# A change to a kernel

A Trainium2 kernel in raw Bass. Each change is traced through the code before it is run; then its result is given, and at the end why.

## The inputs

The reference program's inputs, by name, type and shape:

~~~text
x: float32 [12500, 64]
src: int32 [212500]
dst: int32 [212500]
edge_attr_32: float32 [212500, 32]
edge_type_200: int32 [212500]
L0_gnn_r: float32 [200, 64]
L0_gnn_W: float32 [64, 64]
L1_gnn_W1: float32 [64, 160]
L1_gnn_b1: float32 [64]
L1_gnn_W2: float32 [64, 64]
L1_gnn_b2: float32 [64]
L1_gnn_w_ih: float32 [192, 64]
L1_gnn_w_hh: float32 [192, 64]
L1_gnn_b_ih: float32 [192]
L1_gnn_b_hh: float32 [192]
L2_gnn_W1: float32 [64, 128]
L2_gnn_b1: float32 [128]
L2_gnn_W2: float32 [128, 64]
L2_gnn_b2: float32 [64]
L2_gnn_eps: float32 [1]
L3_gnn_W_l: float32 [64, 64]
L3_gnn_b_l: float32 [64]
L3_gnn_W_r: float32 [64, 64]
~~~

## The kernel

This version passes the check below. Parts that the changes do not touch are left out, as marked.

~~~python
from contextlib import ExitStack
import concourse.bass as bass
from concourse import mybir
ALU = mybir.AluOpType
ACT = mybir.ActivationFunctionType
AX_X = mybir.AxisListType.X
F32 = mybir.dt.float32
BF16 = mybir.dt.bfloat16
I32 = mybir.dt.int32
P = 128
N_NODES = 12500
N_EDGES = 212500
F = 64
EDGE_F = 32
HID = 128
J = 104
NP = J * P
JG = 4
GN = JG * P
GROUPS = J // JG
CHUNKS = 4
JC = J // CHUNKS
# ... lines 23 to 28 left out
EP = TILES * P
# ... lines 30 to 33 left out
EPS = 1e-5
# ... lines 35 to 38 left out
assert GROUPS % 2 == 0 and J % CHUNKS == 0 and PAD_NODE + P <= NP <= PACK * P and HALF <= P
def need(eng, sem, value):
    if not (isinstance(value, int) and value <= 0):
        eng.wait_ge(sem, value)
def first_then_loop(eng, n):
# ... lines 44 to 50 stand in the diff
            return c.enter_context(nc.sbuf_tensor(name, shape, dt))
        def psum(c, name, shape, dt=F32):
            return c.enter_context(nc.psum_tensor(name, shape, dt))
        def lasting_sem(name):
            return ctx.enter_context(nc.semaphore(name))
        stage_sems = []
        def sem(name):
            stage_sems.append(nc.alloc_semaphore(name=name))
            return stage_sems[-1]
# ... lines 60 to 66 left out
        h2_tab = nc.dram_tensor("h2_tab", [NP, F], F32).ap()
# ... lines 68 to 72 left out
        x_nm = sb(ctx, "x_nm", [P, J, F])
        h_nm = sb(ctx, "h_nm", [P, J, F])
        acc_t = sb(ctx, "acc_t", [P, NP])
# ... lines 76 to 81 left out
        rcnt = sb(ctx, "rcnt", [P, J])
# ... lines 83 to 86 left out
        ident = sb(ctx, "ident", [P, P])
        identb = sb(ctx, "identb", [P, P], BF16)
        iotab = sb(ctx, "iotab", [P, P], BF16)
        pidx = sb(ctx, "pidx", [P, 1])
        spare_row = sb(ctx, "spare_row", [P, 1])
        earlier = sb(ctx, "earlier", [P, P])
        zero_t = sb(ctx, "zero_t", [P, P])
# ... lines 94 to 102 stand in the diff
        b22_sb = sb(ctx, "b22_sb", [P, F])
        eps1 = sb(ctx, "eps1", [P, 1])
        wl3_sb = sb(ctx, "wl3_sb", [F, F])
        wr3_sb = sb(ctx, "wr3_sb", [F + 1, F])
        passed = lasting_sem("passed")
        def hold(eng, semaphore, value):
            if not (isinstance(value, int) and value <= 0):
                eng.wait_ge(semaphore, value)
                eng.sem_inc(passed, 1)
        slot_done = [[lasting_sem(f"slot_done{b}_{k}") for k in range(K)] for b in range(2)]
# ... lines 113 to 168 stand in the diff
        with ExitStack() as ph:
            norm = Norm(ph, 0, dinv)
            cols_i = sb(ph, "cols_i", [P, 2, TILES], I32)
            hi_b = sb(ph, "hi_b", [P, TILES], BF16)
            one_lo = sb(ph, "one_lo", [P, 2, P, K], BF16)
            one_hi = sb(ph, "one_hi", [P, 2, J, K], BF16)
            iota_k = sb(ph, "iota_k", [P, P, K], BF16)
# ... lines 176 to 182 stand in the diff
            rows = sb(ph, "rows", [1, 5, SUPERS])
            deg = sb(ph, "deg", [P, 3, J])
# ... lines 185 to 190 stand in the diff
            ranges_ready, ranges_turned, range_cols, ranges_spread = (
                sem("ranges_ready"), sem("ranges_turned"), sem("range_cols"), sem("ranges_spread"))
# ... lines 193 to 198 stand in the diff
                    sp.dma_start(cols_i[:, 0, :], src_cols).then_inc(ids_in, 16)
                    sp.dma_start(cols_i[:, 1, :], dst_cols).then_inc(ids_in, 16)
                    sp.dma_start(x_nm[:, :, :], by_node(x_in)).then_inc(x_loaded, 16)
                    sp.wait_ge(zeros_ready, 1)
                    for k in range(PARTS):
                        sp.dma_start(parts[k].rearrange("(p j) f -> p (j f)", p=P),
                                     acc_t[:, 0:(J + 1) * F]).then_inc(zeroed, 16)
# ... lines 206 to 208 left out
                def _(pool):
                    pool.iota(iota_i[:, :], [[1, P]], base=0, channel_multiplier=0).then_inc(iotas, 1)
                    pool.iota(pidx_i[:, :], [[1, 1]], base=0, channel_multiplier=1).then_inc(iotas, 1)
                    pool.memset(zero_b[:, :], 0.0).then_inc(zero_ready, 1)
                    pool.memset(zero_t[:, :], 0.0).then_inc(zero_ready, 1)
# ... lines 214 to 232 stand in the diff
                    def step(ins):
                        nonlocal n
                        n += 1
                        ins.then_inc(prep, 1)
# ... lines 237 to 242 left out
                    step(dve.tensor_copy(iota_k[:, :, :], iotab[:, :, None].to_broadcast([P, P, K])))
                    step(dve.tensor_scalar(ident[:, :], iotab[:, :], pidx[:, 0:1], None, ALU.is_equal))
                    step(dve.tensor_scalar(identb[:, :], iotab[:, :], pidx[:, 0:1], None, ALU.is_equal))
                    step(dve.tensor_scalar(earlier[:, :], iotab[:, :], pidx[:, 0:1], None, ALU.is_lt))
# ... lines 247 to 255 stand in the diff
                    step(dve.tensor_copy(dstf[:, 0:TILES], cols_i[:, 1, :]))
                    settled()
# ... lines 258 to 268 left out
                    dve.tensor_reduce(range_p[:, 0, :], by_step, AX_X, ALU.min).then_inc(ranges_ready, 1)
                    dve.tensor_reduce(range_p[:, 1, :], by_step, AX_X, ALU.max).then_inc(ranges_ready, 1)
# ... lines 271 to 331 left out
                def _(pe):
# ... lines 333 to 340 left out
                    pe.matmul(ps_deg[:, 0:J], identb[:, :], zero_b[:, 0:J], start=True, stop=False,
                              skip_group_check=True)
                    for i in first_then_loop(pe, HALF):
                        for b in range(2):
# ... lines 345 to 347 left out
                            for k in range(K):
                                last = pe.matmul(ps_deg[:, 0:J], one_lo[:, b, :, k], one_hi[:, b, :, k], start=False,
                                                 stop=False, skip_group_check=True)
                            last.then_inc(counted, 1)
                    pe.wait_ge(range_cols, 1)
                    for c in range(2):
                        for row, column in enumerate((0, 2, 3)):
                            last = pe.matmul(ps_b[:, row, c * P:c * P + HALF],
# ... lines 356 to 361 stand in the diff
        def window_parts(i, b, eng, table=meta):
            return window_parts_of(2 * i + b, eng, table)
        def before(eng, s):
            return eng.value_load(cumx[0:1, bass.ds(s, 1)], min_val=0, max_val=SUPERS * P)
        def further(eng, base, w):
            return nc.s_assert_within(base + (w + 1) * P, 0, BASE_MAX, skip_runtime_bounds_check_because=
                                      "windows end with the one that holds the greatest destination")
        end_stage()
        with ExitStack() as ph:
# ... lines 371 to 386 left out
            win_in = [sem(f"l0_win_in{b}") for b in range(2)]
            win_x, rel_f, rel_ready, dst_spread, src_spread = (
                sem(f"l0_{n}") for n in ("win_x", "rel_f", "rel_ready", "dst_spread", "src_spread"))
            hot_ready, same_ready, dup_ready, ndup_ready, small, at_ready = (
                sem(f"l0_{n}") for n in ("hot_ready", "same_ready", "dup_ready", "ndup_ready", "small", "at_ready"))
# ... lines 392 to 395 left out
            with nc.Block() as block:
# ... lines 397 to 469 left out
                def _(pe):
# ... lines 471 to 493 left out
                    for i in first_then_loop(pe, HALF):
                        for b in range(2):
# ... lines 496 to 521 left out
                            pe.matmul(ps_msg[:, b, K - 1, :], zero_t[:, :], u_win[:, b, :], start=False, stop=True,
                                      skip_group_check=True).then_inc(msg_done, 1)
# ... lines 524 to 560 left out
        with ExitStack() as ph:
# ... lines 562 to 570 left out
            HJ = J // 2
# ... lines 572 to 577 left out
                def _(sp):
                    for c in range(2):
                        for k in range(PARTS):
                            sp.dma_start(sums[k][:, c * HJ:(c + 1) * HJ, :],
                                         by_node(parts[k])[:, c * HJ:(c + 1) * HJ, :]).then_inc(part_in[k][c], 16)
                @block.gpsimd
                def _(pool):
                    for c in range(2):
                        for k in (2, 3):
                            pool.wait_ge(part_in[k][c], 16)
                        cc = slice(c * HJ, (c + 1) * HJ)
                        pool.tensor_tensor(sums[2][:, cc, :], sums[2][:, cc, :], sums[3][:, cc, :],
                                           ALU.add).then_inc(pairs_added, 1)
# ... lines 591 to 638 left out
                def _(act):
                    for i in first_then_loop(act, GROUPS // 2):
                        for b in range(2):
                            g = 2 * i + b
                            act.wait_ge(agg_turned, g + 1)
                            need(act, out_ready, g - 1)
                            nc.scalar.activation(agg_t[:, b, :, :], ps_at[:, b, 0:2, :], ACT.Copy).then_inc(agg_t_ready, 1)
            c3.close()
            norm = Norm(ph, 1, smalls_before=5 * CHUNKS)
            h_st = sb(ph, "h_st", [P, 2, JG, F])
            h_t = sb(ph, "h_t", [P, 2, 2, P])
            ab = sb(ph, "ab", [P, 2, 2, JG, F])
            ps_ht = psum(ph, "ps_ht", [P, 2, 4, P])
            ps_ab = psum(ph, "ps_ab", [P, 2, 2, 4 * F])
            staged, turned, turned_copied, ab_done, ab_copied = (
                sem(f"n1_{n}") for n in ("staged", "turned", "turned_copied", "ab_done", "ab_copied"))
# ... lines 655 to 668 left out
                def _(pool):
                    pool.wait_ge(normed, 2 * CHUNKS)
                    for i in first_then_loop(pool, GROUPS // 2):
                        for b in range(2):
                            g = 2 * i + b
                            hold(pool, turned, g - 1)
                            pool.tensor_copy(h_st[:, b, :, :], h_nm[:, bass.ds(g * JG, JG), :]).then_inc(staged, 1)
# ... lines 676 to 693 left out
                def _(act):
                    norm.activation(act)
                    for i in first_then_loop(act, GROUPS // 2):
                        for b in range(2):
                            g = 2 * i + b
                            act.wait_ge(turned, g + 1)
                            need(act, ab_done, g - 1)
                            nc.scalar.activation(h_t[:, b, :, :], ps_ht[:, b, 0:2, :], ACT.Copy).then_inc(turned_copied, 1)
# ... lines 702 to 730 left out
        with ExitStack() as ph:
# ... lines 732 to 749 left out
            iota_set, cleared, ones_ready, win_x, rel_f, rel_ready, dst_spread, hot_t_ready, hot_ready = (
# ... lines 751 to 754 left out
            pre_main, pre_done, pre_added, act_ready, seg_main, acc_done = (
                sem(f"l1_{n}") for n in ("pre_main", "pre_done", "pre_added", "act_ready", "seg_main", "acc_done"))
            with nc.Block() as block:
                @block.sync
                def _(sp):
                    for i in first_then_loop(sp, TURNS):
                        for r in range(RING):
# ... lines 762 to 767 left out
                            sp.dma_start(edge[:, r, :], edge_t[:, bass.ds(s * ST, ST)]).then_inc(edge_in[r], 16)
                            sp.dma_start(b_win[:, r, :], b_tab[bass.ds(base, P), :]).then_inc(win_in[r], 16)
                            with sp.If(more > 0):
                                seen = before(sp, s)
                                with sp.Fori(0, more) as w:
                                    hold(sp, pre_main, s + 1)
                                    hold(sp, prex_done, seen + w + 1)
                                    sp.dma_start(b_win[:, r, :],
                                                 b_tab[bass.ds(further(sp, base, w), P), :]).then_inc(win_x, 16)
                                    hold(sp, win_x, (seen + w + 1) * 16)
                @block.gpsimd
                def _(pool):
                    gather_rows(pool, idx, idx_in, a_tab, a_rows, landed, pre_added)
                @block.vector
                def _(dve):
                    def one_hots(b, offsets):
# ... lines 784 to 793 stand in the diff
                        dve.tensor_scalar(rel[:, b, :], dstf[:, bass.ds(s * K, K)], base_all[:, bass.ds(s, 1)], -1.0,
                                          ALU.subtract, ALU.max).then_inc(rel_f, 1)
                        dve.wait_ge(rel_f, s + 1)
                        dve.tensor_scalar(relb[:, b, :], rel[:, b, :], float(P), None, ALU.min).then_inc(rel_ready, 1)
                    def accumulate(b, s, base):
                        cols = acc_t[0:F + 1, bass.ds(base, P)]
                        need(dve, acc_done, s)
                        dve.wait_ge(seg_main, s + 1)
                        dve.tensor_tensor(cols, cols, ps_seg[0:F + 1, b, 0, :], ALU.add).then_inc(acc_done, 1)
# ... lines 803 to 865 left out
                def _(pe):
# ... lines 867 to 894 left out
                    for i in first_then_loop(pe, TURNS):
                        for r in range(RING):
# ... lines 897 to 932 left out
                            pe.matmul(ps_pre[:, b, K - 1, :], zero_t[:, :], b_win[:, r, :], start=False, stop=True,
                                      skip_group_check=True).then_inc(pre_done, 1)
# ... lines 935 to 938 left out
                def _(act):
                    act.wait_ge(ones_ready, 1)
                    for i in first_then_loop(act, TURNS):
                        for r in range(RING):
                            s = RING * i + r
                            b = r % 2
                            hold(act, pre_added, s + 1)
# ... lines 946 to 970 stand in the diff
                    sp.dma_start(cnt_tab.rearrange("(a j) p -> a (j p)", a=1), acc_t[F:F + 1, :]).then_inc(cnt_out, 16)
# ... lines 972 to 1085 stand in the diff
                rows_of = sb(ph, f"h_rows{layer}", [P, RING, K, F])
                rel = sb(ph, f"rel{layer}", [P, K])
                hot = sb(ph, f"hot{layer}", [P, 2, K, P])
                ps_seg = psum(ph, f"ps_seg{layer}", [P, 2, 4, P])
                ps_iota = psum(ph, f"ps_iota{layer}", [P, 4, P])
                idx_in = [sem(f"l{layer}_idx_in{r}") for r in range(RING)]
                landed = [sem(f"l{layer}_landed{r}") for r in range(RING)]
                cleared, iota_set, rel_ready, hot_ready, seg_main, seg_done, acc_done, segx_hot, segx_done = (
                    sem(f"l{layer}_{n}") for n in ("cleared", "iota_set", "rel_ready", "hot_ready", "seg_main",
                                                   "seg_done", "acc_done", "segx_hot", "segx_done"))
                with nc.Block() as block:
                    @block.sync
                    def _(sp):
                        load_indices(sp, idx, idx_in, landed)
                    @block.gpsimd
                    def _(pool):
                        gather_rows(pool, idx, idx_in, table, rows_of, landed, seg_done)
                    @block.vector
                    def _(dve):
# ... lines 1105 to 1108 left out
                        dve.memset(acc_t[0:F, :], 0.0).then_inc(cleared, 1)
                        dve.wait_ge(iota_set, 1)
                        dve.wait_ge(cleared, 1)
                        for i in first_then_loop(dve, TURNS):
                            for r in range(RING):
# ... lines 1114 to 1122 left out
                                cols = acc_t[0:F, bass.ds(base, P)]
# ... lines 1124 to 1165 left out
        with ExitStack() as ph:
            c6 = ExitStack()
            h_st = sb(c6, "h_st6", [P, 2, JG, F])
# ... lines 1169 to 1174 left out
            staged, turned, z_ready, hid_done, hid_ready, out_ready, upd_ready, x_done = (
                sem(f"n3_{n}") for n in ("staged", "turned", "z_ready", "hid_done", "hid_ready", "out_ready",
                                         "upd_ready", "x_done"))
            with nc.Block() as block:
                @block.gpsimd
                def _(pool):
                    for i in first_then_loop(pool, GROUPS // 2):
                        for b in range(2):
                            g = 2 * i + b
                            hold(pool, turned, g - 1)
                            pool.tensor_copy(h_st[:, b, :, :], h_nm[:, bass.ds(g * JG, JG), :]).then_inc(staged, 1)
                @block.tensor
                def _(pe):
                    def turn(b, g):
                        pe.wait_ge(staged, g + 1)
                        hold(pe, z_ready, g - 1)
                        for q in range(JG):
                            last = pe.transpose(ps_h[:, b, q * P:(q + 1) * P], h_st[:, b, q, :], ident[:, :])
                        last.then_inc(turned, 1)
# ... lines 1194 to 1220 left out
                def _(dve):
                    def finish(b, g):
                        cols = bass.ds(g * JG, JG)
                        dve.wait_ge(out_ready, g + 1)
                        dve.tensor_tensor(upd[:, b, :, :], ps_out[:, b, 0:JG, :],
                                          b22_sb[:, None, :].to_broadcast([P, JG, F]), ALU.add).then_inc(upd_ready, 1)
                        dve.wait_ge(upd_ready, g + 1)
                        dve.tensor_tensor(x_nm[:, cols, :], x_nm[:, cols, :], upd[:, b, :, :], ALU.add).then_inc(x_done, 1)
# ... lines 1229 to 1241 left out
            norm = Norm(ph, 3, smalls_before=13 * CHUNKS)
            with nc.Block() as block:
                @block.vector
                def _(dve):
                    norm.vector(dve)
                @block.scalar
                def _(act):
                    norm.activation(act)
                @block.sync
                def _(sp):
                    norm.store(sp, h3_tab, 2)
# ... lines 1253 to 1255 left out
        with ExitStack() as ph:
            h_st = sb(ph, "h_st7", [P, 2, JG, F])
            acc_st = sb(ph, "acc_st", [F, 2, GN])
            h_t = sb(ph, "h_t7", [F + 1, 2, GN])
# ... lines 1260 to 1263 left out
            ones_set, staged, acc_staged, turned, h_t_ready, l_done, r_done, meaned, summed, x_done, stored = (
                sem(f"n4_{n}") for n in ("ones_set", "staged", "acc_staged", "turned", "h_t_ready", "l_done", "r_done",
                                         "meaned", "summed", "x_done", "stored"))
            with nc.Block() as block:
# ... lines 1268 to 1300 left out
                def _(act):
                    for i in first_then_loop(act, GROUPS // 2):
                        for b in range(2):
                            g = 2 * i + b
                            act.wait_ge(turned, g + 1)
                            need(act, r_done, g - 1)
                            nc.scalar.activation(h_t[0:F, b, :], ps_h[:, b, :], ACT.Copy).then_inc(h_t_ready, 1)
                @block.vector
                def _(dve):
                    dve.memset(h_t[F:F + 1, :, :], 1.0).then_inc(ones_set, 1)
                    for i in first_then_loop(dve, GROUPS // 2):
                        for b in range(2):
                            g = 2 * i + b
                            cols = bass.ds(g * JG, JG)
# ... lines 1315 to 1320 left out
                            dve.tensor_tensor(lin[:, b, :, :], lin[:, b, :, :], ps_r[:, b, 0:JG, :],
                                              ALU.add).then_inc(summed, 1)
                            dve.wait_ge(summed, g + 1)
                            dve.scalar_tensor_tensor(out=x_nm[:, cols, :], in0=lin[:, b, :, :], scalar=0.0,
                                                     in1=x_nm[:, cols, :], op0=ALU.max, op1=ALU.add).then_inc(x_done, 1)
                @block.sync
                def _(sp):
                    for c in range(2):
                        cc = slice(c * (J // 2), (c + 1) * (J // 2))
                        sp.wait_ge(x_done, (c + 1) * GROUPS // 2)
                        sp.dma_start(by_node(out)[:, cc, :], x_nm[:, cc, :]).then_inc(stored, 16)
                    sp.wait_ge(stored, 32)
def _laid_out(v, np):
    def f32(shape):
        return np.zeros(shape, np.float32)
# ... lines 1336 to 1342 left out
    edge_t = f32((EDGE_F + 1, EP))
    edge_t[:EDGE_F, :N_EDGES] = v["edge_attr_32"].T
    edge_t[EDGE_F] = 1.0
    def twice(w):
        a = f32((2 * F, 2 * F))
        a[:F, :F] = w
# ... lines 1349 to 1358 stand in the diff
        "src_cols": ids["src"].T,
        "dst_cols": ids["dst"].T,
        "edge_t": edge_t,
# ... lines 1362 to 1371 stand in the diff
        "b22": v["L2_gnn_b2"][None],
        "eps_in": v["L2_gnn_eps"][None],
        "wl3": v["L3_gnn_W_l"].T,
        "wr3b": np.concatenate([v["L3_gnn_W_r"].T, v["L3_gnn_b_l"][None]], 0),
# ... lines 1376 to 1389 left out
~~~

## The check

Each version is built for the chip and then run in the instruction-level simulator with its race detector on. The run must end, and the outputs must be finite and agree with the reference within bounds. A version can fail by a data race, a semaphore race, a deadlock, NaN or inf, wrong values, a read of memory that it has not written, or a refusal by the build. The simulator fills memory that was never written with NaN and refuses most reads of bytes that still belong to an earlier tile.

## Change 1, to the kernel above

~~~diff
--- before.py
+++ after.py
@@ -44,7 +44,7 @@
     yield 0
     with eng.Fori(1, n) as i:
         yield i
-def gnn_kernel(nc, x_in, src_steps, src_cols, dst_cols, edge_t, w0bd, w1ab, w1c, w2b, wgate, bih, bhh,
+def gnn_kernel(nc, x_in, src_steps, src_cols, dst_cols, edge_t, w0bd, w1ab, w1c, w2x, wihx, whx,
                w21, b21, w22, b22, eps_in, wl3, wr3b, out):
     with ExitStack() as ctx:
         def sb(c, name, shape, dt=F32):
@@ -94,9 +94,8 @@
         w0_sb = sb(ctx, "w0_sb", [P, P])
         w1ab_sb = sb(ctx, "w1ab_sb", [P, 2 * P])
         w1c_sb = sb(ctx, "w1c_sb", [EDGE_F + 1, F])
-        w2_sb = sb(ctx, "w2_sb", [F + 1, F])
-        wg_sb = sb(ctx, "wg_sb", [P, 4 * F])
-        bg_sb = sb(ctx, "bg_sb", [P, 4 * F])
+        whx_sb = sb(ctx, "whx_sb", [P, 2, 3 * F])
+        wc_sb = sb(ctx, "wc_sb", [F + 2, 4 * F])
         w21_sb = sb(ctx, "w21_sb", [F, HID])
         b21_sb = sb(ctx, "b21_sb", [HID, 1])
         w22_sb = sb(ctx, "w22_sb", [HID, F])
@@ -113,56 +112,58 @@
         (centered, squared, var_ready, rooted, normed, table_stored, ln_small) = (
             lasting_sem(n) for n in ("centered", "squared", "var_ready", "rooted", "normed", "table_stored", "ln_small"))
         class Norm:
-            def __init__(self, c, turn, scale=None, smalls_before=0):
+            def __init__(self, c, turn, scale=None, smalls_before=0, bounds=None):
                 self.sq = sb(c, f"sq_{turn}", [P, J, F])
                 self.st = sb(c, f"st_{turn}", [P, 5, J])
                 self.scale = scale
                 self.chunks_before = turn * CHUNKS
-                self.smalls_before = smalls_before
+                self.smalls = smalls_before
+                bounds = bounds or [c * JC for c in range(CHUNKS + 1)]
+                self.chunks = [slice(bounds[c], bounds[c + 1]) for c in range(CHUNKS)]
+            def small(self, dve, ins):
+                ins.then_inc(ln_small, 1)
+                self.smalls += 1
+                dve.wait_ge(ln_small, self.smalls)
+            def center(self, dve, c):
+                st, cc = self.st, self.chunks[c]
+                width = cc.stop - cc.start
+                self.small(dve, dve.tensor_reduce(st[:, 0, cc], x_nm[:, cc, :], AX_X, ALU.add))
+                self.small(dve, dve.tensor_scalar(st[:, 1, cc], st[:, 0, cc], -1.0 / F, None, ALU.mult))
+                dve.tensor_tensor(h_nm[:, cc, :], x_nm[:, cc, :], st[:, 1, cc, None].to_broadcast([P, width, F]),
+                                  ALU.add).then_inc(centered, 1)
+            def variance(self, dve, c):
+                st, cc = self.st, self.chunks[c]
+                dve.wait_ge(squared, self.chunks_before + c + 1)
+                self.small(dve, dve.tensor_reduce(st[:, 2, cc], self.sq[:, cc, :], AX_X, ALU.add))
+                dve.tensor_scalar(st[:, 3, cc], st[:, 2, cc], 1.0 / F, EPS, ALU.mult, ALU.add).then_inc(var_ready, 1)
+            def rescale(self, dve, c):
+                st, cc = self.st, self.chunks[c]
+                width = cc.stop - cc.start
+                dve.wait_ge(rooted, self.chunks_before + c + 1)
+                self.small(dve, dve.reciprocal(st[:, 1, cc], st[:, 4, cc]))
+                if self.scale is not None:
+                    self.small(dve, dve.tensor_tensor(st[:, 1, cc], st[:, 1, cc], self.scale[:, cc], ALU.mult))
+                dve.scalar_tensor_tensor(out=h_nm[:, cc, :], in0=h_nm[:, cc, :], scalar=0.0,
+                                         in1=st[:, 1, cc, None].to_broadcast([P, width, F]), op0=ALU.max,
+                                         op1=ALU.mult).then_inc(normed, 1)
             def vector(self, dve):
-                st, before, n = self.st, self.chunks_before, self.smalls_before
-                parts_of = [slice(c * JC, (c + 1) * JC) for c in range(CHUNKS)]
-                for c, cc in enumerate(parts_of):
-                    dve.tensor_reduce(st[:, 0, cc], x_nm[:, cc, :], AX_X, ALU.add).then_inc(ln_small, 1)
-                    n += 1
-                    dve.wait_ge(ln_small, n)
-                    dve.tensor_scalar(st[:, 1, cc], st[:, 0, cc], -1.0 / F, None, ALU.mult).then_inc(ln_small, 1)
-                    n += 1
-                    dve.wait_ge(ln_small, n)
-                    dve.tensor_tensor(h_nm[:, cc, :], x_nm[:, cc, :], st[:, 1, cc, None].to_broadcast([P, JC, F]),
-                                      ALU.add).then_inc(centered, 1)
-                for c, cc in enumerate(parts_of):
-                    dve.wait_ge(squared, before + c + 1)
-                    dve.tensor_reduce(st[:, 2, cc], self.sq[:, cc, :], AX_X, ALU.add).then_inc(ln_small, 1)
-                    n += 1
-                    dve.wait_ge(ln_small, n)
-                    dve.tensor_scalar(st[:, 3, cc], st[:, 2, cc], 1.0 / F, EPS, ALU.mult,
-                                      ALU.add).then_inc(var_ready, 1)
-                for c, cc in enumerate(parts_of):
-                    dve.wait_ge(rooted, before + c + 1)
-                    dve.reciprocal(st[:, 1, cc], st[:, 4, cc]).then_inc(ln_small, 1)
-                    n += 1
-                    dve.wait_ge(ln_small, n)
-                    if self.scale is not None:
-                        dve.tensor_tensor(st[:, 1, cc], st[:, 1, cc], self.scale[:, cc], ALU.mult).then_inc(ln_small, 1)
-                        n += 1
-                        dve.wait_ge(ln_small, n)
-                    dve.scalar_tensor_tensor(out=h_nm[:, cc, :], in0=h_nm[:, cc, :], scalar=0.0,
-                                             in1=st[:, 1, cc, None].to_broadcast([P, JC, F]), op0=ALU.max,
-                                             op1=ALU.mult).then_inc(normed, 1)
+                for part in (self.center, self.variance, self.rescale):
+                    for c in range(CHUNKS):
+                        part(dve, c)
+            def square(self, act, c):
+                cc = self.chunks[c]
+                act.wait_ge(centered, self.chunks_before + c + 1)
+                nc.scalar.activation(self.sq[:, cc, :], h_nm[:, cc, :], ACT.Square).then_inc(squared, 1)
+            def root(self, act, c):
+                cc = self.chunks[c]
+                act.wait_ge(var_ready, self.chunks_before + c + 1)
+                nc.scalar.activation(self.st[:, 4, cc], self.st[:, 3, cc], ACT.Sqrt).then_inc(rooted, 1)
             def activation(self, act):
-                before = self.chunks_before
-                for c in range(CHUNKS):
-                    cc = slice(c * JC, (c + 1) * JC)
-                    act.wait_ge(centered, before + c + 1)
-                    nc.scalar.activation(self.sq[:, cc, :], h_nm[:, cc, :], ACT.Square).then_inc(squared, 1)
-                for c in range(CHUNKS):
-                    cc = slice(c * JC, (c + 1) * JC)
-                    act.wait_ge(var_ready, before + c + 1)
-                    nc.scalar.activation(self.st[:, 4, cc], self.st[:, 3, cc], ACT.Sqrt).then_inc(rooted, 1)
+                for part in (self.square, self.root):
+                    for c in range(CHUNKS):
+                        part(act, c)
             def store(self, sp, table, stored_before):
-                for c in range(CHUNKS):
-                    cc = slice(c * JC, (c + 1) * JC)
+                for c, cc in enumerate(self.chunks):
                     sp.wait_ge(normed, self.chunks_before + c + 1)
                     sp.dma_start(by_node(table)[:, cc, :], h_nm[:, cc, :]).then_inc(table_stored, 16)
                 sp.wait_ge(table_stored, 16 * CHUNKS * (stored_before + 1))
@@ -176,7 +177,8 @@
             iota_i = sb(ph, "iota_i", [P, P], I32)
             pidx_i = sb(ph, "pidx_i", [P, 1], I32)
             zero_b = sb(ph, "zero_b", [P, J], BF16)
-            bias_i = sb(ph, "bias_i", [P, 3 * F])
+            w2x_sb = sb(ph, "w2x_sb", [F + 2, F + 2])
+            wihx_sb = sb(ph, "wihx_sb", [F + 2, 4 * F])
             range_p = sb(ph, "range_p", [P, 2, SUPERS])
             range_c = sb(ph, "range_c", [HALF, 2, 4])
             more_i = sb(ph, "more_i", [HALF, 2, 2], I32)
@@ -185,6 +187,7 @@
             ps_deg = psum(ph, "ps_deg", [P, 512])
             ps_t = psum(ph, "ps_t", [P, 4, P])
             ps_b = psum(ph, "ps_b", [P, 3, 2 * P])
+            ps_wc = psum(ph, "ps_wc", [P, 512])
             ids_in, x_loaded, w_loaded, biases_in = sem("ids_in"), sem("x_loaded"), sem("w_loaded"), sem("biases_in")
             iotas, zeros_ready, zeroed, idents = sem("iotas"), sem("zeros_ready"), sem("zeroed"), sem("idents")
             prep = sem("prep")
@@ -193,6 +196,7 @@
             los, his, counted = sem("los"), sem("his"), sem("counted")
             zero_ready, codes_ready, deg_ready, deg_rooted = (
                 sem("zero_ready"), sem("codes_ready"), sem("deg_ready"), sem("deg_rooted"))
+            b2_negated, gate_folded, gate_kept = sem("b2_negated"), sem("gate_folded"), sem("gate_kept")
             with nc.Block() as block:
                 @block.sync
                 def _(sp):
@@ -214,19 +218,20 @@
                     pool.memset(acc_t[:, 0:(J + 1) * F], 0.0).then_inc(zeros_ready, 1)
                 @block.scalar
                 def _(act):
-                    loads = ((w0_sb, w0bd), (w1ab_sb, w1ab), (w1c_sb, w1c), (w2_sb, w2b), (wg_sb, wgate),
+                    loads = ((w0_sb, w0bd), (w1ab_sb, w1ab), (w1c_sb, w1c), (w2x_sb, w2x), (wihx_sb, wihx), (whx_sb, whx),
                              (w21_sb, w21), (b21_sb, b21), (w22_sb, w22), (wl3_sb, wl3), (wr3_sb, wr3b))
                     for tile, source in loads:
-                        act.dma_start(tile[:, :], source).then_inc(w_loaded, 16)
+                        act.dma_start(tile[...], source).then_inc(w_loaded, 16)
                     act.dma_start(b22_sb[:, :], b22.to_broadcast([P, F])).then_inc(w_loaded, 16)
-                    act.dma_start(bias_i[:, :], bih.to_broadcast([P, 3 * F])).then_inc(biases_in, 16)
-                    act.dma_start(bg_sb[:, 0:2 * F], bhh[:, 0:2 * F].to_broadcast([P, 2 * F])).then_inc(biases_in, 16)
-                    act.dma_start(bg_sb[:, 3 * F:4 * F], bhh[:, 2 * F:3 * F].to_broadcast([P, F])).then_inc(biases_in, 16)
                     act.dma_start(eps1[:, :], eps_in.to_broadcast([P, 1])).then_inc(biases_in, 16)
                     act.wait_ge(w_loaded, 16 * (len(loads) + 1))
+                    nc.scalar.activation(w2x_sb[0:F, F + 1:F + 2], w2x_sb[0:F, F:F + 1], ACT.Copy,
+                                         scale=-1.0).then_inc(b2_negated, 1)
                     act.wait_ge(deg_ready, 1)
                     nc.scalar.activation(deg[:, 2, :], deg[:, 0, :], ACT.Sqrt).then_inc(deg_rooted, 1)
                     norm.activation(act)
+                    act.wait_ge(gate_folded, 1)
+                    nc.scalar.activation(wc_sb[:, :], ps_wc[0:F + 2, 0:4 * F], ACT.Copy).then_inc(gate_kept, 1)
                 @block.vector
                 def _(dve):
                     n = 0
@@ -247,9 +252,7 @@
                     step(dve.tensor_scalar(spare_row[:, :], pidx[:, :], float(NP), None, ALU.add))
                     settled()
                     dve.sem_inc(idents, 1)
-                    dve.wait_ge(biases_in, 64)
-                    step(dve.tensor_tensor(bg_sb[:, 0:2 * F], bg_sb[:, 0:2 * F], bias_i[:, 0:2 * F], ALU.add))
-                    step(dve.tensor_copy(bg_sb[:, 2 * F:3 * F], bias_i[:, 2 * F:3 * F]))
+                    dve.wait_ge(biases_in, 16)
                     step(dve.tensor_scalar(eps1[:, :], eps1[:, :], 1.0, None, ALU.add))
                     dve.wait_ge(ids_in, 32)
                     step(dve.tensor_copy(srcf[:, :], cols_i[:, 0, :]))
@@ -356,6 +359,9 @@
                                              range_c[:, c, column:column + 1].to_broadcast([HALF, P]),
                                              ident[0:HALF, 0:HALF], start=True, stop=True)
                     last.then_inc(ranges_spread, 1)
+                    pe.wait_ge(b2_negated, 1)
+                    pe.matmul(ps_wc[0:F + 2, 0:4 * F], w2x_sb[:, :], wihx_sb[:, :], start=True,
+                              stop=True).then_inc(gate_folded, 1)
         def window_parts_of(s, eng, table=meta):
             word = eng.value_load(table[0:1, bass.ds(s, 1)], min_val=0, max_val=BASE_MAX * PACK + PACK - 1)
             return word // PACK, word % PACK
@@ -784,10 +790,11 @@
                         return dve.tensor_tensor(hot[:, b, :, :], ps_iota[:, 0:1, :].to_broadcast([P, K, P]),
                                                  offsets[:, :, None].to_broadcast([P, K, P]), ALU.is_equal)
                     dve.tensor_copy(ps_iota[:, 0, :], iotab[:, :]).then_inc(iota_set, 1)
-                    dve.memset(acc_t[:, :], 0.0).then_inc(cleared, 1)
+                    dve.memset(acc_t[0:F, :], 0.0).then_inc(cleared, 1)
+                    dve.memset(acc_t[F:F + 2, :], 1.0).then_inc(cleared, 1)
                     dve.memset(act_rows[:, :, :, :], 1.0).then_inc(ones_ready, 1)
                     dve.wait_ge(iota_set, 1)
-                    dve.wait_ge(cleared, 1)
+                    dve.wait_ge(cleared, 2)
                     def relate(b, s):
                         need(dve, dst_spread, s - 1)
                         need(dve, hot_ready, s - 1)
@@ -946,25 +953,25 @@
                             nc.scalar.activation(act_rows[:, b, :, 0:F], pre[:, b, :, :], ACT.Relu).then_inc(act_ready, 1)
         end_stage()
         with ExitStack() as ph:
-            c5 = ExitStack()
-            h_st = sb(c5, "h_st5", [P, 2, JG, F])
-            acc_st = sb(c5, "acc_st5", [F + 1, 2, GN])
-            ha_t = sb(c5, "ha_t", [P, 2, GN])
-            gates = sb(c5, "gates", [P, 2, JG, 4 * F])
-            rz = sb(c5, "rz", [P, 2, JG, 2 * F])
-            cand = sb(c5, "cand", [P, 2, JG, F])
-            new = sb(c5, "new", [P, 2, JG, F])
-            mix = sb(c5, "mix", [P, 2, JG, F])
-            cnt_j = sb(c5, "cnt_j", [J, P])
-            cnt_n = sb(c5, "cnt_n", [P, J])
-            ps_ha = psum(c5, "ps_ha", [P, 2, GN])
-            ps_g = psum(c5, "ps_g", [P, 2, JG, 4 * F])
-            ps_c = psum(c5, "ps_c", [P, 512])
+            GBUF = 3
+            HBUF = 2
+            CNT_AT = GROUPS // 2
+            ends = (8, 15, 21, GROUPS)
+            norm = Norm(ph, 2, smalls_before=9 * CHUNKS, bounds=[0] + [e * JG for e in ends])
+            h_t = sb(ph, "h_t5", [P, HBUF, 2, P])
+            rz = sb(ph, "rz", [P, GBUF, JG, 2 * F])
+            cand = sb(ph, "cand", [P, GBUF, JG, F])
+            new = sb(ph, "new", [P, GBUF, JG, F])
+            mix = sb(ph, "mix", [P, GBUF, JG, F])
+            cnt_j = sb(ph, "cnt_j", [J, P])
+            cnt_n = sb(ph, "cnt_n", [P, J])
+            ps_g = psum(ph, "ps_g", [P, GBUF, JG, 4 * F])
+            ps_ht = psum(ph, "ps_ht5", [P, HBUF, 4, P])
             cnt_out, cnt_back, cnt_turned, cnt_copied, cnt_max = (
                 sem(f"n2_{n}") for n in ("cnt_out", "cnt_back", "cnt_turned", "cnt_copied", "cnt_max"))
-            acc_staged, staged, ha_done, ha_copied, g_done, g_biased, rz_ready, rh, pre_n, n_ready, d1, d2, d3, x_done = (
-                sem(f"n2_{n}") for n in ("acc_staged", "staged", "ha_done", "ha_copied", "g_done", "g_biased", "rz_ready", "rh",
-                                         "pre_n", "n_ready", "d1", "d2", "d3", "x_done"))
+            h_turned, h_t_ready, g_done, rz_ready, rh, pre_n, n_ready, d1, d2, d3, x_done = (
+                sem(f"n2_{n}") for n in ("h_turned", "h_t_ready", "g_done", "rz_ready", "rh", "pre_n", "n_ready", "d1",
+                                         "d2", "d3", "x_done"))
             with nc.Block() as block:
                 @block.sync
                 def _(sp):
@@ -972,114 +979,122 @@
                     sp.wait_ge(cnt_out, 16)
                     sp.dma_start(cnt_j[:, :], cnt_tab).then_inc(cnt_back, 16)
                     sp.wait_ge(cnt_back, 16)
+                    norm.store(sp, h2_tab, 1)
+                @block.tensor
+                def _(pe):
+                    def turn(g):
+                        if g >= HBUF:
+                            pe.wait_ge(h_t_ready, g - HBUF + 1)
+                        for q in range(2):
+                            j = g * JG + 2 * q
+                            last = pe.transpose(ps_ht[:, g % HBUF, q, :],
+                                                h_nm[:, j:j + 2, :].rearrange("p a f -> p (a f)"), ident[:, :])
+                        last.then_inc(h_turned, 1)
+                    turn(0)
+                    for g in range(GROUPS):
+                        if g + 1 < GROUPS:
+                            turn(g + 1)
+                        pe.wait_ge(h_t_ready, g + 1)
+                        if g >= GBUF:
+                            pe.wait_ge(pre_n, g - GBUF + 1)
+                        for q in range(JG):
+                            j = g * JG + q
+                            pe.matmul(ps_g[:, g % GBUF, q, :], acc_t[0:F + 2, j * P:(j + 1) * P], wc_sb[:, :],
+                                      start=True, stop=False, skip_group_check=True)
+                            last = pe.matmul(ps_g[:, g % GBUF, q, 0:3 * F], h_t[:, g % HBUF, q // 2, :],
+                                             whx_sb[:, q % 2, :], start=False, stop=True, skip_group_check=True)
+                        last.then_inc(g_done, 1)
+                        if g == CNT_AT:
+                            pe.wait_ge(cnt_back, 16)
+                            pe.transpose(ps_ht[:, 0, 2, 0:J], cnt_j[:, :], ident[0:J, 0:J]).then_inc(cnt_turned, 1)
+                @block.scalar
+                def _(act):
+                    def keep_turned(g):
+                        act.wait_ge(h_turned, g + 1)
+                        if g >= HBUF:
+                            act.wait_ge(g_done, g - HBUF + 1)
+                        nc.scalar.activation(h_t[:, g % HBUF, :, :], ps_ht[:, g % HBUF, 0:2, :],
+                                             ACT.Copy).then_inc(h_t_ready, 1)
+                    def tanh(g):
+                        act.wait_ge(pre_n, g + 1)
+                        if g >= GBUF:
+                            act.wait_ge(d3, g - GBUF + 1)
+                        nc.scalar.activation(new[:, g % GBUF, :, :], cand[:, g % GBUF, :, :],
+                                             ACT.Tanh).then_inc(n_ready, 1)
+                    keep_turned(0)
+                    keep_turned(1)
+                    for g in range(GROUPS):
+                        act.wait_ge(g_done, g + 1)
+                        if g >= GBUF:
+                            act.wait_ge(d2, g - GBUF + 1)
+                        nc.scalar.activation(rz[:, g % GBUF, :, :], ps_g[:, g % GBUF, :, 0:2 * F],
+                                             ACT.Sigmoid).then_inc(rz_ready, 1)
+                        if g + 2 < GROUPS:
+                            keep_turned(g + 2)
+                        if g >= 1:
+                            tanh(g - 1)
+                        if g == CNT_AT + 1:
+                            act.wait_ge(cnt_turned, 1)
+                            nc.scalar.activation(cnt_n[:, :], ps_ht[:, 0, 2, 0:J], ACT.Copy).then_inc(cnt_copied, 1)
+                        for c, end in enumerate(ends[:-1]):
+                            if g == end + 3:
+                                norm.square(act, c)
+                            if g == end + 4:
+                                norm.root(act, c)
+                    tanh(GROUPS - 1)
+                    norm.square(act, CHUNKS - 1)
+                    norm.root(act, CHUNKS - 1)
                 @block.gpsimd
                 def _(pool):
-                    def blend(b, g):
-                        cols = bass.ds(g * JG, JG)
+                    for g in range(GROUPS):
+                        cols = slice(g * JG, (g + 1) * JG)
+                        b = g % GBUF
                         pool.wait_ge(n_ready, g + 1)
-                        need(pool, x_done, g - 1)
-                        pool.tensor_tensor(mix[:, b, :, :], h_st[:, b, :, :], new[:, b, :, :], ALU.subtract).then_inc(d1, 1)
+                        if g >= GBUF:
+                            pool.wait_ge(x_done, g - GBUF + 1)
+                        pool.tensor_tensor(mix[:, b, :, :], h_nm[:, cols, :], new[:, b, :, :], ALU.subtract).then_inc(d1, 1)
                         pool.wait_ge(d1, g + 1)
                         pool.tensor_tensor(mix[:, b, :, :], mix[:, b, :, :], rz[:, b, :, F:2 * F], ALU.mult).then_inc(d2, 1)
-                    for i in first_then_loop(pool, GROUPS // 2):
-                        for b in range(2):
-                            g = 2 * i + b
-                            hold(pool, ha_done, g - 1)
-                            hold(pool, d1, g - 1)
-                            pool.tensor_copy(h_st[:, b, :, :], h_nm[:, bass.ds(g * JG, JG), :]).then_inc(staged, 1)
-                            if not (isinstance(g, int) and g == 0):
-                                blend(1 - b, g - 1)
-                    blend(1, GROUPS - 1)
-                @block.tensor
-                def _(pe):
-                    pe.wait_ge(cnt_back, 16)
-                    pe.transpose(ps_c[:, 0:J], cnt_j[:, :], ident[0:J, 0:J]).then_inc(cnt_turned, 1)
-                    def gate_sums(b, g):
-                        pe.wait_ge(ha_copied, g + 1)
-                        need(pe, g_biased, g - 1)
-                        for q in range(JG):
-                            last = pe.matmul(ps_g[:, b, q, :], ha_t[:, b, q * P:(q + 1) * P], wg_sb[:, :],
-                                             start=True, stop=True)
-                        last.then_inc(g_done, 1)
-                    for i in first_then_loop(pe, GROUPS // 2):
-                        for b in range(2):
-                            g = 2 * i + b
-                            pe.wait_ge(staged, g + 1)
-                            hold(pe, ha_copied, g - 1)
-                            for q in range(JG):
-                                pe.transpose(ps_ha[0:F, b, q * P:(q + 1) * P], h_st[:, b, q, :], ident[:, :])
-                            pe.wait_ge(acc_staged, g + 1)
-                            pe.matmul(ps_ha[F:2 * F, b, :], w2_sb[:, :], acc_st[:, b, :],
-                                      start=True, stop=True).then_inc(ha_done, 1)
-                            if not (isinstance(g, int) and g == 0):
-                                gate_sums(1 - b, g - 1)
-                    gate_sums(1, GROUPS - 1)
-                @block.scalar
-                def _(act):
-                    def gate_functions(b, g):
-                        act.wait_ge(g_biased, g + 1)
-                        need(act, d2, g - 1)
-                        nc.scalar.activation(rz[:, b, :, :], gates[:, b, :, 0:2 * F], ACT.Sigmoid).then_inc(rz_ready, 1)
-                        act.wait_ge(pre_n, g + 1)
-                        need(act, d3, g - 1)
-                        nc.scalar.activation(new[:, b, :, :], cand[:, b, :, :], ACT.Tanh).then_inc(n_ready, 1)
-                    act.wait_ge(cnt_turned, 1)
-                    nc.scalar.activation(cnt_n[:, :], ps_c[:, 0:J], ACT.Copy).then_inc(cnt_copied, 1)
-                    for i in first_then_loop(act, GROUPS // 2):
-                        for b in range(2):
-                            g = 2 * i + b
-                            hold(act, ha_done, g - 1)
-                            nc.scalar.activation(acc_st[:, b, :], acc_t[0:F + 1, bass.ds(g * GN, GN)],
-                                                 ACT.Copy).then_inc(acc_staged, 1)
-                            act.wait_ge(ha_done, g + 1)
-                            need(act, g_done, g - 1)
-                            nc.scalar.activation(ha_t[:, b, :], ps_ha[:, b, :], ACT.Copy).then_inc(ha_copied, 1)
-                            if not (isinstance(g, int) and g == 0):
-                                gate_functions(1 - b, g - 1)
-                    gate_functions(1, GROUPS - 1)
+                        pool.wait_ge(d2, g + 1)
+                        pool.tensor_tensor(mix[:, b, :, :], mix[:, b, :, :], new[:, b, :, :], ALU.add).then_inc(d3, 1)
                 @block.vector
                 def _(dve):
-                    dve.wait_ge(cnt_copied, 1)
-                    dve.tensor_scalar(rcnt[:, :], cnt_n[:, :], 1.0, None, ALU.max).then_inc(cnt_max, 1)
-                    dve.wait_ge(cnt_max, 1)
-                    dve.reciprocal(rcnt[:, :], rcnt[:, :]).then_inc(cnt_max, 1)
-                    def finish(b, g):
-                        cols = bass.ds(g * JG, JG)
-                        dve.wait_ge(d2, g + 1)
-                        dve.tensor_tensor(mix[:, b, :, :], mix[:, b, :, :], new[:, b, :, :], ALU.add).then_inc(d3, 1)
+                    def update(g):
+                        cols = slice(g * JG, (g + 1) * JG)
                         dve.wait_ge(d3, g + 1)
-                        dve.tensor_tensor(x_nm[:, cols, :], x_nm[:, cols, :], mix[:, b, :, :], ALU.add).then_inc(x_done, 1)
-                    for i in first_then_loop(dve, GROUPS // 2):
-                        for b in range(2):
-                            g = 2 * i + b
-                            dve.wait_ge(g_done, g + 1)
-                            need(dve, pre_n, g - 1)
-                            need(dve, rz_ready, g - 1)
-                            dve.tensor_tensor(gates[:, b, :, :], ps_g[:, b, :, :],
-                                              bg_sb[:, None, :].to_broadcast([P, JG, 4 * F]), ALU.add).then_inc(g_biased, 1)
-                            if not (isinstance(g, int) and g == 0):
-                                finish(1 - b, g - 1)
-                            dve.wait_ge(rz_ready, g + 1)
-                            need(dve, n_ready, g - 1)
-                            dve.tensor_tensor(cand[:, b, :, :], rz[:, b, :, 0:F], gates[:, b, :, 3 * F:4 * F],
-                                              ALU.mult).then_inc(rh, 1)
-                            dve.wait_ge(rh, g + 1)
-                            dve.tensor_tensor(cand[:, b, :, :], cand[:, b, :, :], gates[:, b, :, 2 * F:3 * F],
-                                              ALU.add).then_inc(pre_n, 1)
-                    finish(1, GROUPS - 1)
+                        dve.tensor_tensor(x_nm[:, cols, :], x_nm[:, cols, :], mix[:, g % GBUF, :, :],
+                                          ALU.add).then_inc(x_done, 1)
+                    for g in range(GROUPS):
+                        b = g % GBUF
+                        dve.wait_ge(rz_ready, g + 1)
+                        if g >= GBUF:
+                            dve.wait_ge(n_ready, g - GBUF + 1)
+                        dve.tensor_tensor(cand[:, b, :, :], rz[:, b, :, 0:F], ps_g[:, b, :, 2 * F:3 * F],
+                                          ALU.mult).then_inc(rh, 1)
+                        dve.wait_ge(rh, g + 1)
+                        dve.tensor_tensor(cand[:, b, :, :], cand[:, b, :, :], ps_g[:, b, :, 3 * F:4 * F],
+                                          ALU.add).then_inc(pre_n, 1)
+                        if g >= 2:
+                            update(g - 2)
+                        if g == CNT_AT + 3:
+                            dve.wait_ge(cnt_copied, 1)
+                            dve.tensor_scalar(rcnt[:, :], cnt_n[:, :], -1.0, 1.0, ALU.add, ALU.max).then_inc(cnt_max, 1)
+                            dve.wait_ge(cnt_max, 1)
+                            dve.reciprocal(rcnt[:, :], rcnt[:, :]).then_inc(cnt_max, 1)
+                        for c, end in enumerate(ends[:-1]):
+                            if g == end + 2:
+                                dve.wait_ge(x_done, end)
+                                norm.center(dve, c)
+                            if g == end + 4:
+                                norm.variance(dve, c)
+                            if g == end + 5:
+                                norm.rescale(dve, c)
+                    update(GROUPS - 2)
+                    update(GROUPS - 1)
                     dve.wait_ge(x_done, GROUPS)
-            c5.close()
-            norm = Norm(ph, 2, smalls_before=9 * CHUNKS)
-            with nc.Block() as block:
-                @block.vector
-                def _(dve):
-                    norm.vector(dve)
-                @block.scalar
-                def _(act):
-                    norm.activation(act)
-                @block.sync
-                def _(sp):
-                    norm.store(sp, h2_tab, 1)
+                    norm.center(dve, CHUNKS - 1)
+                    norm.variance(dve, CHUNKS - 1)
+                    norm.rescale(dve, CHUNKS - 1)
         def edge_sums(layer, table):
             with ExitStack() as ph:
                 idx = sb(ph, f"idx{layer}", [P, RING, K], I32)
@@ -1349,10 +1364,19 @@
         a[F:, F:] = w
         return a
     w1, wih, whh = v["L1_gnn_W1"], v["L1_gnn_w_ih"], v["L1_gnn_w_hh"]
-    gate = f32((2 * F, 4 * F))
-    gate[:F, :2 * F] = whh[:2 * F].T
-    gate[:F, 3 * F:] = whh[2 * F:].T
-    gate[F:, :3 * F] = wih.T
+    w2x = f32((F + 2, F + 2))
+    w2x[:F, :F] = v["L1_gnn_W2"]
+    w2x[:F, F] = v["L1_gnn_b2"]
+    w2x[F:, F + 1] = 1.0
+    wihx = f32((F + 2, 4 * F))
+    wihx[:F, :2 * F] = wih[:2 * F].T
+    wihx[:F, 3 * F:] = wih[2 * F:].T
+    wihx[F, :2 * F] = v["L1_gnn_b_ih"][:2 * F]
+    wihx[F, 3 * F:] = v["L1_gnn_b_ih"][2 * F:]
+    wihx[F + 1, :3 * F] = v["L1_gnn_b_hh"]
+    whx = f32((2 * F, 2, 3 * F))
+    whx[:F, 0] = whh.T
+    whx[F:, 1] = whh.T
     return {
         "x_in": x,
         "src_steps": ids["src"].reshape(SUPERS, K, P).transpose(0, 2, 1),
@@ -1362,10 +1386,9 @@
         "w0bd": twice(v["L0_gnn_W"]),
         "w1ab": np.concatenate([twice(w1[:, :F].T), twice(w1[:, F:2 * F].T)], 1),
         "w1c": np.concatenate([w1[:, 2 * F:].T, v["L1_gnn_b1"][None]], 0),
-        "w2b": np.concatenate([v["L1_gnn_W2"].T, v["L1_gnn_b2"][None]], 0),
-        "wgate": gate,
-        "bih": v["L1_gnn_b_ih"][None],
-        "bhh": v["L1_gnn_b_hh"][None],
+        "w2x": w2x,
+        "wihx": wihx,
+        "whx": whx,
         "w21": v["L2_gnn_W1"],
         "b21": v["L2_gnn_b1"][:, None],
         "w22": v["L2_gnn_W2"],
~~~

### Trace

1. Hunks in order.
 - Signature: `w2x, wihx, whx` replace `w2b, wgate, bih, bhh`.
 - Lasting SBUF: `whx_sb` [P,2,192] and `wc_sb` [66,256] replace `w2_sb`, `wg_sb`, `bg_sb`.
 - `Norm`: split into `center`, `variance`, `rescale`, `square`, `root`; `bounds` and `self.smalls` are new.
 - Stage 0: `w2x_sb`, `wihx_sb`, `ps_wc` and semaphores `b2_negated`, `gate_folded`, `gate_kept`; the bias loads go, and `biases_in` is awaited at 16.
 - Stage L1: `acc_t[0:F]` is set to 0, `acc_t[F:F+2]` to 1, and `cleared` is awaited at 2.
 - Gate stage: rewritten as unrolled loops. `ps_g` has three slots, `ps_ht` two, and Norm 2 is interleaved with bounds from `ends = (8, 15, 21, GROUPS)`.
 - Host layout: `w2x`, `wihx`, `whx`.

2. Loads. `loads` now has 11 entries plus `b22`, so `w_loaded` reaches 192 = 16*12, the awaited value. `biases_in` has one DMA left, `eps1`, giving 16, as awaited. `whx_sb` is 3-D, and `tile[...]` covers it against source (128,2,192). The activation negates `w2x_sb[0:F, F]` into column F+1 after the full `w_loaded`. Rows F and F+1 of that column come from the DMA as 1.0. PE waits `b2_negated`, which also implies `wihx_sb` has landed. These inputs are written before use.

3. Folded algebra. `ps_wc = w2x^T @ wihx`. Rows m < 64 give W2 folded with w_ih. Row 64 gives b2·w_ih. Row 65 gives -b2·w_ih + b_ih + b_hh, because `w2x[F:, F+1] = 1.0`. `acc_t` row 64 holds count+1 and row 65 holds 1, so the sum is count·b2·w_ih plus both biases. Columns 128:192 receive the hidden candidate part and 192:256 the input part. DVE multiplies r by `2 * F:3 * F` and adds `3 * F:4 * F`, which matches. `rcnt` uses `-1.0` then max 1, which undoes the extra 1. The values agree.

4. PSUM of stage 0. Does `ps_wc` share a bank with `ps_b`? `ps_b` is 3072 bytes, following two 2048-byte tensors. If tensors were packed by byte, `ps_wc` would begin at 7168 and its 1024 used bytes would end at 8192, in the same bank as row 2 of `ps_b`. Whether the allocator rounds to banks is not in the printed lines, and neither are the readers of `ps_b`. No finding rests on this.

5. `acc_t` clearing. Both DVE memsets increment `cleared`, and DVE waits for 2 before `accumulate` touches rows 0:65. Row 65 stays 1. The gate matmul reads exactly rows 0:66. Closed for the printed lines.

6. Gate-stage space. `ps_g` is 3*4*256*4 = 12288 bytes, six banks. `ps_ht5` is 4096 bytes, two banks. The total is 16384, exactly PSUM. One `q` slice is 1024 bytes, two per bank. Each pair runs start=True then start=False before the next `q` starts, so the next clear of the bank's bits comes after that sum is finished. `h_t` holds two 64-feature tiles by partition, and `whx_sb[:, q % 2, :]` zeroes the wrong half. Correct.

7. First trips. PE `turn(0)` and `turn(1)` need no wait. ACT keeps both, making `h_t_ready` 2. PE g=0 makes `g_done` 1, then ACT runs sigmoid(0) and waits `h_turned` 3 for `keep_turned(2)`. PE g=1 issues `turn(2)` after `h_t_ready` 1. That advances. PE g=3 waits `pre_n` 1 before reusing slot 0, after both readers: DVE waits `rz_ready`, so the sigmoid read is covered too. Pool's `d3` gates `new`, `d2` gates `rz`, and `x_done` gates `mix`. The ring is sound.

8. Middle trip, the count. At g=13 PE has issued `turn(14)` into bank 0 of `ps_ht`, then waits `h_t_ready` 14 and `pre_n` 11, then writes `ps_ht[:, 0, 2, 0:J]` in that same bank. ACT's `keep_turned(14)` reads `ps_ht[:, 0, 0:2, :]` and is published as `h_t_ready` 15. Does any PE wait order the count transpose after that read? `cnt_back` concerns the DMA, and `h_t_ready` 14 covers group 13 in bank 1. None does. The bytes are disjoint, but the Trainium skill's PSUM page says two engines on one bank and quadrant collide even at different addresses. The g=13 matmuls (eight fp32 ones) sit between, so an actual overlap depends on timing. A possible B.

9. Norm 2, chunk 0, end=8. DVE runs `center` at g=10, after `update(8)` and `x_done` 8. ACT squares at g=11. DVE runs `variance` at g=12, having needed `rz_ready` 13, which ACT issues before its `root` at g=12. DVE runs `rescale` at g=13. `center` overwrites `h_nm` groups 0–7 only. Pool's reads of them precede the `d3` values DVE waited for, and PE's transposes precede `g_done`. No cycle and no race.

10. Chunk 1, end=15: center 17, square 18, variance and root 19, rescale 20. All lie below 26.

11. Chunk 2, end=21. `GROUPS` = 104/4 = 26, so g ends at 25. `center` is at 23, `square` at 24, `variance` and `root` at 25. `if g == end + 5` needs g = 26, which `range(GROUPS)` never yields. Is chunk 2 rescaled after the loop? The tail reads `norm.center(dve, CHUNKS - 1)`, `norm.variance(dve, CHUNKS - 1)`, `norm.rescale(dve, CHUNKS - 1)`, so only chunk 3. `norm.rescale(dve, 2)` is never emitted.

12. Consequence. Norms 0 and 1 leave `normed` at 8. Norm 2 adds one each for chunks 0, 1 and 3, ending at 11. `store` has `chunks_before` = 8 and waits 9, 10, 11, 12. The wait for 11 is met by chunk 3's increment, so chunk 2 is stored unscaled. The wait for 12 is never met inside this block: `rescale` is the only code that increments `normed`, and DVE has no more calls here. SP stays there, the block cannot end, and Norm 3, which would add more, lies in a later block.

13. Could the tail mask this? DVE's last `rescale` waits `rooted` 12. ACT issues roots 0–3, so 12 is reached and DVE finishes normally. `ln_small` counts only emitted calls through `self.smalls`, so it does not stall. Only SP is stuck, at `sp.wait_ge(normed, 12)`.

14. Weighing. The shared bank in step 8 comes earlier in the stage but depends on timing, or on a detector that works per bank. The missing `rescale` for chunk 2 is certain on every schedule: `normed` stops at 11 against a wait for 12. A hang is the expected failure, with the bank conflict the main alternative.

Verdict before the run: it deadlocks (chance of passing: 2 in 100).

### Result

The version failed with a data race.

~~~text
PsumBankConflict: PSUM bank conflict (core 0): Activation READ(ps_ht5) and the earlier PE WRITE(ps_ht5) both use PSUM bank 6, partitions 0-31, and nothing orders them: the earlier instruction is PE instruction #17451 and engine Activation is only synchronized with PE instructions through #17442.
Prior Instruction I-6300 :  PE Matmult wait:S[n2_cnt_back]>=16 out=[dt.float32@ps_ht5_set+256:[[1024, 128], [1, 104]]] in=[dt.float32@ident_set:[[128, 104], [1, 104]], dt.float32@cnt_j_set:[[128, 104], [1, 128]]] start_tensor_calc=True stop_tensor_calc=True is_transpose=True tile_size=(128, 128) tile_position=(0, 0)  update:S[n2_cnt_turned]++1
Current Instruction I-6566 : ACT Activation wait:S[n2_g_done]>=13 out=[dt.float32@h_t5_set:[[512, 128], [1, 256]]] in=[dt.float32@ps_ht5_set:[[1024, 128], [1, 256]], 0, 1, 0] func=ActivationFunctionType.Copy  update:S[n2_h_t_ready]++1
~~~

## Trying a fix

Step 8: I-6300, the count transpose, is #17451; I-6566 is `keep_turned(14)`, synchronized only through #17442. PE must await `h_t_ready` 15 first. `turn(18)` likewise needs `cnt_copied`, since `h_t_ready` 17 precedes that bank 6 read. Steps 11 and 12 also hold: chunk 2 needs `rescale`.

~~~diff
--- before.py
+++ after.py
@@ -986,4 +986,6 @@
                         if g >= HBUF:
                             pe.wait_ge(h_t_ready, g - HBUF + 1)
+                        if g == CNT_AT + 5:
+                            pe.wait_ge(cnt_copied, 1)
                         for q in range(2):
                             j = g * JG + 2 * q
@@ -1007,4 +1009,5 @@
                         if g == CNT_AT:
                             pe.wait_ge(cnt_back, 16)
+                            pe.wait_ge(h_t_ready, CNT_AT + 2)
                             pe.transpose(ps_ht[:, 0, 2, 0:J], cnt_j[:, :], ident[0:J, 0:J]).then_inc(cnt_turned, 1)
                 @block.scalar
@@ -1094,4 +1097,5 @@
                     dve.wait_ge(x_done, GROUPS)
                     norm.center(dve, CHUNKS - 1)
+                    norm.rescale(dve, CHUNKS - 2)
                     norm.variance(dve, CHUNKS - 1)
                     norm.rescale(dve, CHUNKS - 1)
~~~

ACT reaches `keep_turned(14)` from `g_done` 13 and `h_turned` 15, and the count copy needs PE only through `turn(16)`, so neither new wait closes a cycle. The added `rescale` finds `rooted` 11, brings `normed` to 12 and Norm 2 to 16 small steps, which Norm 3's start of 52 expects. No space is added. A later fault that the race hid, or the numerical bounds, is the remaining risk; a pass is likely. Chance of passing: 86 in 100.

The patched version passed the check.

The run confirms the three hunks together: no race, no hang, values within bounds. It was not run on a chip. It proves neither the `cnt_copied` wait nor the added `rescale` alone; the code asks for both. The patch cures the fault by real order, with the count still inside the loop. It gives up the freedom of PE's count transpose to run ahead of ACT's copy of group 14. The check found no other fault in the patched version.

## Why change 1 failed

The deciding rule is the Trainium skill's PSUM page: two engines on one bank and quadrant must be ordered, even at different addresses. Before the change the count had a PSUM tensor of its own, `ps_c`, and was turned ahead of the loop, so no pipelined copy used its bank. On a chip the hazard is real: an actual overlap raises PSUM_COLLISION and can corrupt the read, though whether these two overlap in time is not run.

The trace in hindsight. Step 8 found the pair, and its ordering analysis holds. Step 14 went wrong by ranking it as dependent on timing, "or on a detector that works per bank". The check reports a PSUM bank conflict wherever order is missing, and here it is missing on every schedule. The pair also sits at group 14, before `sp.wait_ge(normed, 12)` can be the last thing left.

Step 8 also stopped too early: it did not follow the count's read on ACT to `turn(18)`, PE's first write of that bank after `turn(16)`. `turn(16)` is ordered before that read, because `keep_turned(16)` waits for it ahead of the count copy; `turn(18)` had no order with the read. That second pair is not run by itself; the patched version orders it.

Steps 11 and 12 stand by the code, but the hang they predict was not run. The patched version lacks that fault, because it rescales chunk 2 after the loop.

To carry over. When a one-off PE write is put into a spare row of a PSUM bank that a pipelined loop also uses, check by bank that the one-off write is ordered, before or after, with each of the other engine's accesses to that bank, and that each later PE write there is ordered, before or after, with the one-off row's own read. An unordered pair counts as a race however many instructions lie between, and it can precede a certain hang later in the stage.
